# Ordering the Pool clear of the LoRA B staging buffer, which reuses the rope-weight staging area, at the start of the last attention group

A Trainium2 kernel in raw Bass, reviewed for correctness before it was run.

## The reference

~~~python
import numpy as np
import jax
import jax.numpy as jnp
def _softmax(x, axis=-1):
    return jax.nn.softmax(x, axis=axis)
def _gelu(x):
    return jax.nn.gelu(x, approximate=True)
def _silu(x):
    return jax.nn.silu(x)
def _sigmoid(x):
    return jax.nn.sigmoid(x)
def _layernorm(x, axis=-1, eps=1e-05):
    m = jnp.mean(x, axis=axis, keepdims=True)
    v = jnp.var(x, axis=axis, keepdims=True)
    return (x - m) / jnp.sqrt(v + eps)
def _scatter_add(tgt, idx, src, axis=0):
    return tgt.at[idx].add(src)
def _segment_sum(src, seg, n):
    return jax.ops.segment_sum(src, seg, n)
kernel_name = 'mk_recurrent_d1_jaxref_r8_95ae8a'
def setup_inputs(seed: int=0):
    np.random.seed(seed)
    _w = jnp.asarray
    def _L0_attn_setup():
        import jax, jax.numpy as jnp
        import numpy as np
        D_MODEL, N_HEADS, LATENT, ROPE = (512, 128, 64, 64)
        HEAD_DIM = D_MODEL // N_HEADS
        B, S = (2, 128)
        key = jax.random.key(seed)
        ks = jax.random.split(key, 9)
        def w(k, i, o):
            return jax.random.normal(k, (i, o), dtype=jnp.float32) * (1.0 / np.sqrt(i))
        return {'x': jax.random.normal(ks[0], (B, S, D_MODEL), dtype=jnp.float32), 'Wq_down': w(ks[1], D_MODEL, LATENT), 'Wq_up': w(ks[2], LATENT, N_HEADS * HEAD_DIM), 'Wq_rope': w(ks[3], D_MODEL, N_HEADS * ROPE), 'Wkv_down': w(ks[4], D_MODEL, LATENT), 'Wk_up': w(ks[5], LATENT, N_HEADS * HEAD_DIM), 'Wv_up': w(ks[6], LATENT, N_HEADS * HEAD_DIM), 'Wk_rope': w(ks[7], D_MODEL, ROPE), 'Wo': w(ks[8], N_HEADS * HEAD_DIM, D_MODEL)}
    _L0_attn_in = _L0_attn_setup()
    def _L0_ffn_setup():
        import jax, jax.numpy as jnp
        import numpy as np
        LORA_SCALING = 1.0 / 2.0
        def _qlora_linear(x, wq, A, B):
            w = jnp.tile(wq, (1, 4))
            base = x @ w.T
            lora = x @ A.T @ B.T
            return base + lora * LORA_SCALING
        key = jax.random.key(seed)
        ks = jax.random.split(key, 10)
        d, h, r = (512, 1376, 2)
        return {'x': jax.random.normal(ks[0], (16, 1, d), dtype=jnp.float32), 'w1q': jax.random.normal(ks[1], (h, d // 4), dtype=jnp.float32) * 0.02, 'a1': jax.random.normal(ks[2], (r, d), dtype=jnp.float32) * 0.02, 'b1': jax.random.normal(ks[3], (h, r), dtype=jnp.float32) * 0.02, 'w3q': jax.random.normal(ks[4], (h, d // 4), dtype=jnp.float32) * 0.02, 'a3': jax.random.normal(ks[5], (r, d), dtype=jnp.float32) * 0.02, 'b3': jax.random.normal(ks[6], (h, r), dtype=jnp.float32) * 0.02, 'w2q': jax.random.normal(ks[7], (d, h // 4), dtype=jnp.float32) * 0.02, 'a2': jax.random.normal(ks[8], (r, h), dtype=jnp.float32) * 0.02, 'b2': jax.random.normal(ks[9], (d, r), dtype=jnp.float32) * 0.02}
    _L0_ffn_in = _L0_ffn_setup()
    _d = {'L0_attn_x': _L0_attn_in['x'], 'L0_attn_Wq_down': _L0_attn_in['Wq_down'], 'L0_attn_Wq_up': _L0_attn_in['Wq_up'], 'L0_attn_Wq_rope': _L0_attn_in['Wq_rope'], 'L0_attn_Wkv_down': _L0_attn_in['Wkv_down'], 'L0_attn_Wk_up': _L0_attn_in['Wk_up'], 'L0_attn_Wv_up': _L0_attn_in['Wv_up'], 'L0_attn_Wk_rope': _L0_attn_in['Wk_rope'], 'L0_attn_Wo': _L0_attn_in['Wo'], 'L0_ffn_w1q': _L0_ffn_in['w1q'], 'L0_ffn_a1': _L0_ffn_in['a1'], 'L0_ffn_b1': _L0_ffn_in['b1'], 'L0_ffn_w3q': _L0_ffn_in['w3q'], 'L0_ffn_a3': _L0_ffn_in['a3'], 'L0_ffn_b3': _L0_ffn_in['b3'], 'L0_ffn_w2q': _L0_ffn_in['w2q'], 'L0_ffn_a2': _L0_ffn_in['a2'], 'L0_ffn_b2': _L0_ffn_in['b2']}
    _x0 = _d['L0_attn_x']
    _d['L0_attn_x'] = jax.random.normal(jax.random.fold_in(jax.random.key(seed), 1), (8, 256, 512), dtype=_x0.dtype)
    del _x0
    return _d
def reference(L0_attn_x, L0_attn_Wq_down, L0_attn_Wq_up, L0_attn_Wq_rope, L0_attn_Wkv_down, L0_attn_Wk_up, L0_attn_Wv_up, L0_attn_Wk_rope, L0_attn_Wo, L0_ffn_w1q, L0_ffn_a1, L0_ffn_b1, L0_ffn_w3q, L0_ffn_a3, L0_ffn_b3, L0_ffn_w2q, L0_ffn_a2, L0_ffn_b2):
    def _L0_attn_ref(x, Wq_down, Wq_up, Wq_rope, Wkv_down, Wk_up, Wv_up, Wk_rope, Wo):
        import jax, jax.numpy as jnp
        import numpy as np
        D_MODEL, N_HEADS, LATENT, ROPE = (512, 128, 64, 64)
        HEAD_DIM = D_MODEL // N_HEADS
        B, S = (2, 128)
        b, s, _ = x.shape
        c_q = x @ Wq_down
        c_kv = x @ Wkv_down
        q_c = (c_q @ Wq_up).reshape(b, s, N_HEADS, HEAD_DIM)
        q_r = (x @ Wq_rope).reshape(b, s, N_HEADS, ROPE)
        k_c = (c_kv @ Wk_up).reshape(b, s, N_HEADS, HEAD_DIM)
        v_c = (c_kv @ Wv_up).reshape(b, s, N_HEADS, HEAD_DIM)
        k_r = x @ Wk_rope
        scale = jnp.asarray((HEAD_DIM + ROPE) ** 0.5, x.dtype)
        scores = (jnp.einsum('bqhd,bkhd->bhqk', q_c, k_c) + jnp.einsum('bqhd,bkd->bhqk', q_r, k_r)) / scale
        attn = jax.nn.softmax(scores, axis=-1)
        out = jnp.einsum('bhqk,bkhd->bqhd', attn, v_c)
        out = out.reshape(b, s, N_HEADS * HEAD_DIM)
        return out @ Wo
    def _L0_ffn_ref(x, w1q, a1, b1, w3q, a3, b3, w2q, a2, b2):
        import jax, jax.numpy as jnp
        import numpy as np
        LORA_SCALING = 1.0 / 2.0
        def _qlora_linear(x, wq, A, B):
            w = jnp.tile(wq, (1, 4))
            base = x @ w.T
            lora = x @ A.T @ B.T
            return base + lora * LORA_SCALING
        gate = jax.nn.silu(_qlora_linear(x, w1q, a1, b1))
        up = _qlora_linear(x, w3q, a3, b3)
        return _qlora_linear(gate * up, w2q, a2, b2)
    x = L0_attn_x
    xn = _layernorm(x, axis=-1)
    s = _L0_attn_ref(xn, L0_attn_Wq_down, L0_attn_Wq_up, L0_attn_Wq_rope, L0_attn_Wkv_down, L0_attn_Wk_up, L0_attn_Wv_up, L0_attn_Wk_rope, L0_attn_Wo)
    g = _silu(_L0_ffn_ref(xn, L0_ffn_w1q, L0_ffn_a1, L0_ffn_b1, L0_ffn_w3q, L0_ffn_a3, L0_ffn_b3, L0_ffn_w2q, L0_ffn_a2, L0_ffn_b2))
    x = x + s * g
    return x
_drawn_inputs = setup_inputs
def setup_inputs(seed=0):
    import zlib
    import numpy as np
    out = dict(_drawn_inputs(seed))
    spreads = {}
    factors = {}
    for name, (base, spread) in spreads.items():
        noise = np.random.default_rng([zlib.crc32(name.encode()), seed]).standard_normal(out[name].shape)
        drawn = base * np.exp(spread * noise) if base else spread * noise
        out[name] = jnp.asarray(drawn.astype(out[name].dtype))
    for name, factor in factors.items():
        out[name] = (out[name] * factor).astype(out[name].dtype)
    return out
~~~

## The kernel before

This version failed with a data race:

~~~text
RaceCondition: Single-core race (core 0)
WRITE(b13_raw) without proper synchronization with prior op READ(w_stage) which is Pool instruction #717, but this WRITE is only synchronized with Pool instructions through #716.
Prior Instruction I-2559 :  PL TensorTensor out=[dt.float32r@wl_set+1024:[[2048, 128], [1, 512]]] in=[dt.float32@w_stage_set:[[1024, 128], [1, 512]], dt.float32r@wh_set+1024:[[2048, 128], [1, 512]]] op=AluOpType.subtract  update:S[w_ready]++1
Current Instruction I-2579 :  PL Memset out=[dt.float32@b13_raw_set:[[768, 128], [1, 768]]] mode=Const constant=0  update:S[b_zero]++1
  F
~~~

Parts that the change does not touch are left out, as marked.

~~~python
import concourse.bass as bass
from concourse import mybir
from contextlib import ExitStack
F32 = mybir.dt.float32
F32R = mybir.dt.float32r
ALU = mybir.AluOpType
ACT = mybir.ActivationFunctionType
AX = mybir.AxisListType
B, S, D = 8, 256, 512
T = B * S
H, HD, LAT, ROPE = 128, 4, 64, 64
KD = D // 128
GH, SH = 16, 4
G, NS = H // GH, GH // SH
PH = 2
G2 = H // (PH * NS)
NBP = B // 2
NT = G2 * NBP
SCALE = float(HD + ROPE) ** -0.5
FF = 1376
RANK = 2
FB = FF // 4
FR = [128, 128, FB - 256]
CH = 512
NC = T // CH
NE = 12
NST = 6
EPS = 1e-5
AT_PROBS, AT_W, AT_P, AT_KC, AT_CIN, AT_SLOTS, AT_KX = 65536, 98304, 118784, 136192, 152576, 154624, 195584
def region(nc, offset, *tensors):
    ctx = ExitStack()
    with ctx:
        if offset:
            ctx.enter_context(nc.sbuf_tensor(f"below_{tensors[0][0]}", [128, offset // 4], F32))
        return [ctx.enter_context(nc.sbuf_tensor(name, shape, dt)) for name, shape, dt in tensors]
class AttentionSemaphores:
    def __init__(self, sem, ct_lo):
        self.ct_lo = ct_lo
        self.proj_done = sem("proj_done")
        self.ct_in = [sem(f"ct_in{s}") for s in range(NS)]
        self.st_done = sem("st_done")
        self.av_done = sem("av_done")
        self.o_evac = sem("o_evac")
        self.o_stored = sem("o_stored")
def hold(eng, passed, semaphore, value):
    eng.wait_ge(semaphore, value)
    eng.sem_inc(passed, 1)
def wait(eng, semaphore, value):
    if not (isinstance(value, int) and value <= 0):
        eng.wait_ge(semaphore, value)
def over_chunks(eng, body):
    body(0)
    with eng.Fori(1, NC) as c:
        body(c)
def over_chunks_more(eng, body):
    body(0, True)
    with eng.Fori(1, NC - 1) as c:
        body(c, True)
    body(NC - 1, False)
def load_w(sp, w_stage, wq_rope, g, s, w_staged):
    sp.dma_start(w_stage[:, s % 2, :, :],
                 wq_rope[bass.ds(g // 2, 1), s].rearrange("o p (k a n) -> (o p) k a n", k=KD, a=2)
                 [:, :, bass.ds(g % 2, 1), :].rearrange("p k a n -> p k (a n)")).then_inc(w_staged[s % 2], 16)
def tiles_stored(eng, stored, tiles):
    for i in range(NST):
        uses = [u // NST + 1 for u in tiles if u % NST == i]
        if uses:
            eng.wait_ge(stored[i], 16 * max(uses))
def load_c(sp, c_dram, c_in, g, bp, c_loaded):
    for a in range(2):
        sp.dma_start(c_in[64 + 32 * a:96 + 32 * a, :],
                     c_dram[a, bass.ds(32 * g, 32), bp * CH:(bp + 1) * CH]).then_inc(c_loaded, 16)
def load_attention(sp, o_dram, dst, n, c, loaded):
    for kt in range(KD):
        sp.dma_start(dst[:, kt, :],
                     o_dram[4 * kt:4 * kt + 4, :, bass.ds(c * CH, CH)]
                     .rearrange("g (e r) n -> (g e) r n", e=PH)[:, 16 * n:16 * n + 16, :]).then_inc(loaded, 16)
def attn_ffn_layer(nc, x, wq_down, wq_up, wq_rope, wkv_down, wk_up, wv_up, wk_rope, wo,
                   w1qT, a1T, b1T, w3qT, a3T, b3T, w2qT, a2T, b2T, out):
    v_dram = nc.dram_tensor("v_scratch", [T, H * HD], F32, kind="Internal").ap()
    c_dram = nc.dram_tensor("c_scratch", [2, H * HD, T], F32, kind="Internal").ap()
    o_dram = nc.dram_tensor("o_scratch", [G2, 64, T], F32, kind="Internal").ap()
    r_dram = nc.dram_tensor("r_scratch", [H, CH], F32, kind="Internal").ap()
    x_tok = x.rearrange("b s d -> (b s) d").rearrange("(n p) d -> p n d", p=128)
    out_tok = out.rearrange("b s d -> (b s) d").rearrange("(n p) d -> p n d", p=128)
    top = ExitStack()
    with top:
        def sb(ctx, name, shape, dt=F32):
            return ctx.enter_context(nc.sbuf_tensor(name, shape, dt))
        def sem(name):
            return top.enter_context(nc.semaphore(name))
        passed = sem("passed")
        stored = [sem(f"tile_stored{i}") for i in range(NST)]
        c_loaded = sem("c_loaded")
        ct_hi = sem("ct_hi")
        ct_lo = sem("ct_lo")
        ct_copy = sem("ct_copy")
        w_staged = [sem(f"w_staged{s}") for s in range(2)]
        w_hi = sem("w_hi")
        w_ready = sem("w_ready")
        at_sems = AttentionSemaphores(sem, ct_lo)
        lora_raw, = region(nc, AT_KX, ("lora_raw", [64, T], F32))
        room = ExitStack()
        with room:
            xh = sb(room, "xh", [128, KD, T], F32R)
            xl = sb(room, "xl", [128, KD, T], F32R)
            probs = sb(room, "probs", [128, NS, 2, 2, PH * S])
            w_stage = sb(room, "w_stage", [128, 2, KD, PH * ROPE])
            wh = sb(room, "wh", [128, NS, KD, PH * ROPE], F32R)
            wl = sb(room, "wl", [128, NS, KD, PH * ROPE], F32R)
            stage = sb(room, "stage", [128, NST, CH])
            sb(room, "behind_stage", [128, 1152])
            ident = sb(room, "ident", [128, 128])
            kc = sb(room, "kc", [128, T], F32R)
            krlh = sb(room, "krlh", [128, T], F32R)
            c_in = sb(room, "c_in", [128, CH])
            project_inputs(nc, sb, sem, passed, x_tok, wq_down, wkv_down, wk_rope, a1T, a3T, wv_up, wq_up, wk_up, v_dram, c_dram,
                           xh, xl, kc, krlh, c_in, ident, w_stage, wh, wl, wq_rope, w_staged, w_hi, w_ready, probs, stage,
                           stored, c_loaded, ct_hi, ct_lo, ct_copy, lora_raw)
            parts = attention(nc, sb, sem, at_sems, passed, xh, xl, kc, krlh, c_in, probs, w_stage, wh, wl, wq_rope,
                              w_staged, w_hi, w_ready, ident, v_dram, c_dram, o_dram, stored, c_loaded, ct_hi, ct_lo,
                              ct_copy)
        ends = finish(nc, sb, at_sems, passed, sem, x_tok, xh, xl, parts[5], lora_raw, ident, stored, o_dram, r_dram, wo, w1qT, b1T, w3qT,
                      b3T, w2qT, a2T, b2T, out_tok)
        block = top.enter_context(nc.Block())
        @block.sync
        def _(sp):
            head, tail, rest = ends[0]
            parts[0](sp, head, tail)
            rest(sp)
        @block.gpsimd
        def _(pool):
            head, tail, rest = ends[1]
            parts[1](pool, head, tail)
            rest(pool)
        @block.scalar
        def _(act):
            head, tail, rest = ends[2]
            parts[2](act, head, tail)
            rest(act)
        @block.vector
        def _(dve):
            head, tail, rest = ends[3]
            parts[3](dve, head, tail)
            rest(dve)
        @block.tensor
        def _(pe):
            head, tail, rest = ends[4]
            parts[4](pe, head, tail)
            rest(pe)
def project_inputs(nc, sb, sem, passed, x_tok, wq_down, wkv_down, wk_rope, a1T, a3T, wv_up, wq_up, wk_up, v_dram, c_dram,
                   xh, xl, kc, krlh, c_in, ident, w_stage, wh, wl, wq_rope, w_staged, w_hi, w_ready, probs, stage,
                   stored, c_loaded, ct_hi, ct_lo, ct_copy, lora_raw):
    NTL = CH // 128
    krh = kc[0:64, :]
    x_in = probs[:, :, :, :, :].rearrange("p a b c n -> p (a b c n)").rearrange("p (t d) -> p t d", d=D)
    ctx = ExitStack()
    with ctx:
        xn = sb(ctx, "xn", [128, NTL, D])
        stats = sb(ctx, "stats", [128, T // 128, 6])
        mv = sb(ctx, "mv", [128, T // 128, 2])
        var = sb(ctx, "var", [128, T // 128])
        std = sb(ctx, "std", [128, T // 128])
        rs = sb(ctx, "rs", [128, 4, T // 128])
        ws = sb(ctx, "ws", [128, KD, 256])
        a_raw = sb(ctx, "a_raw", [128, KD, 2 * RANK])
        wsh = sb(ctx, "wsh", [128, KD, 256], F32R)
        wsl = sb(ctx, "wsl", [128, KD, 256], F32R)
        uph = sb(ctx, "uph", [128, 3, D], F32R)
        upl = sb(ctx, "upl", [128, 3, D], F32R)
        cs = sb(ctx, "cs", [128, 2, CH], F32R)
        up_raw = stage[:, 0:3, :]
        tp = [ctx.enter_context(nc.psum_tensor(f"tp{i}", [128, 512], F32)) for i in range(2)]
        cp = ctx.enter_context(nc.psum_tensor("cp", [128, CH], F32))
        kp = ctx.enter_context(nc.psum_tensor("kp", [128, CH], F32))
        ev = [ctx.enter_context(nc.psum_tensor(f"ev{i}", [128, 512], F32)) for i in range(4)]
        a_loaded = sem("a_loaded")
        a_zero = sem("a_zero")
        a_copied = sem("a_copied")
        krh_copied = sem("krh_copied")
        lora_done = sem("lora_raw_done")
        x_loaded = [sem(f"x_loaded{i}") for i in range(NTL + NC - 1)]
        small_loaded = sem("small_loaded")
        up_loaded = sem("up_loaded")
        zeroed = sem("zeroed")
        ident_ready = sem("ident_ready")
        ws_hi = sem("ws_hi")
        ws_ready = sem("ws_ready")
        up_hi = sem("up_hi")
        up_lo = sem("up_lo")
        dve_step = sem("dve_step")
        var_ready = sem("var_ready")
        std_ready = sem("std_ready")
        xn_ready = sem("xn_ready")
        transposed = sem("transposed")
        xh_done = sem("xh_done")
        xl_done = sem("xl_done")
        c_done = sem("c_done")
        kr_done = sem("kr_done")
        c_hi = sem("c_hi")
        c_lo = sem("c_lo")
        krh_done = sem("krh_done")
        krl_done = sem("krl_done")
        ev_done = sem("ev_done")
        act_tiles = sem("act_tiles")
        dve_tiles = sem("dve_tiles")
        def by_vector(u):
            return u % NE % 2 == 1 if u // NE == NC - 1 else u % NE in (3, 8)
        def wait_tile(eng, u):
            done = sum(by_vector(v) == by_vector(u) for v in range(u + 1))
            eng.wait_ge(dve_tiles if by_vector(u) else act_tiles, done)
        def by_launch(t, a, j):
            return t[:, a, :].rearrange("p (g s j r) -> p g s j r", g=G, s=NS, j=2)[:, :, :, j, :]
        def by_group(t, a, j):
            return t[:, a, :].rearrange("p (g j s r) -> p g j s r", g=G, s=NS, j=2)[:, :, j, :, :]
        block = ctx.enter_context(nc.Block())
        @block.sync
        def _(sp):
            for i in range(NTL):
                sp.dma_start(x_in[:, i, :], x_tok[:, i, :]).then_inc(x_loaded[i], 16)
            sp.dma_start(ws[:, :, 0:64], wq_down.rearrange("(k p) n -> p k n", p=128)).then_inc(small_loaded, 16)
            sp.dma_start(ws[:, :, 64:128], wkv_down.rearrange("(k p) n -> p k n", p=128)).then_inc(small_loaded, 16)
            sp.dma_start(ws[:, :, 128:192], wk_rope.rearrange("(k p) n -> p k n", p=128)).then_inc(small_loaded, 16)
            for n, a in enumerate((a1T, a3T)):
                sp.dma_start(a_raw[:, :, RANK * n:RANK * (n + 1)],
                             a.rearrange("(k p) n -> p k n", p=128)).then_inc(a_loaded, 16)
            sp.dma_start(x_in[:, NTL:2 * NTL, :], x_tok[:, NTL:2 * NTL, :]).then_inc(x_loaded[NTL], 16)
            for a, w_up in enumerate((wq_up, wk_up, wv_up)):
                for lo in (0, 64):
                    sp.dma_start(up_raw[lo:lo + 64, a, :], w_up).then_inc(up_loaded, 16)
            for c in range(2, NC):
                sp.dma_start(x_in[:, c * NTL:(c + 1) * NTL, :],
                             x_tok[:, c * NTL:(c + 1) * NTL, :]).then_inc(x_loaded[NTL + c - 1], 16)
            for s in range(2):
                load_w(sp, w_stage, wq_rope, 0, s, w_staged)
            for c in range(NC):
# ... lines 237 to 249 left out
                if c < 2:
                    sp.wait_ge(w_ready, c + 1)
                    load_w(sp, w_stage, wq_rope, 0, c + 2, w_staged)
                if c == 0:
# ... lines 254 to 257 left out
        def _(pool):
# ... lines 259 to 280 left out
            for s in range(NS):
                pool.wait_ge(w_staged[s % 2], 16 * (s // 2 + 1))
                nc.gpsimd.tensor_copy(wh[:, s], w_stage[:, s % 2]).then_inc(w_hi, 1)
                pool.wait_ge(w_hi, s + 1)
                nc.gpsimd.tensor_tensor(wl[:, s], w_stage[:, s % 2], wh[:, s], ALU.subtract).then_inc(w_ready, 1)
            pool.wait_ge(w_ready, NS)
            pool.wait_ge(ct_hi, 1)
            c = kc[64:128, :].rearrange("p (i n) -> p i n", i=4)
# ... lines 289 to 342 left out
        def _(dve):
# ... lines 344 to 405 left out
            for c in range(NC):
                chunk(c)
                if c == 1:
                    dve.wait_ge(ct_hi, 1)
                    nc.vector.tensor_tensor(kc[64:128, 2 * CH:3 * CH], c_in[64:128, :], kc[64:128, 0:CH],
                                            ALU.subtract).then_inc(ct_lo, 1)
        @block.tensor
        def _(pe):
# ... lines 414 to 463 left out
def attention(nc, sb, sem, at_sems, passed, xh, xl, kc, krlh, c_in, probs, w_stage, wh, wl, wq_rope, w_staged, w_hi,
              w_ready, ident, v_dram, c_dram, o_dram, stored, c_loaded, ct_hi, ct_lo, ct_copy):
    KC = 64 + 3 * HD * PH
    STEPS = NBP * NS
    ctx = ExitStack()
    with ctx:
# ... lines 470 to 480 left out
        st = ctx.enter_context(nc.psum_tensor("st", [128, 2, 2, PH * S], F32))
        sx = ctx.enter_context(nc.psum_tensor("sx", [128, 2, 512], F32))
        pj = ctx.enter_context(nc.psum_tensor("pj", [128, 2 * S], F32))
        ob = ctx.enter_context(nc.psum_tensor("ob", [128, 2, S], F32))
        slot_zeroed = sem("slot_zeroed")
        k1_filled = sem("k1_filled")
        vx_filled = sem("vx_filled")
        proj_done = at_sems.proj_done
        qh_done = sem("qh_done")
        ql_done = sem("ql_done")
        s2_done = sem("s2_done")
        k_ready = sem("k_ready")
        ct_in = at_sems.ct_in
        smax_done = sem("smax_done")
        red_done = sem("red_done")
        mt_done = sem("mt_done")
        mrow_ready = sem("mrow_ready")
        mrow_in = [sem(f"mrow_in{i}") for i in range(2)]
        st_done = at_sems.st_done
        exp_done = sem("exp_done")
        v_loaded = sem("v_loaded")
        vx_ready = sem("vx_ready")
        av_done = at_sems.av_done
        o_evac = at_sems.o_evac
        o_stored = at_sems.o_stored
        class At:
            def __init__(self, g, first, last):
                self.g, self.first, self.last = g, first, last
            def live(self, k):
# ... lines 510 to 514 left out
        def groups(eng, body, head, tail):
            at = At(0, True, False)
            for k in range(STEPS):
                body(at, k)
                head(eng, k)
            with eng.Fori(1, G2 - 1) as g:
                at = At(g, False, False)
                for k in range(STEPS):
                    body(at, k)
            at = At(G2 - 1, False, True)
            for k in range(STEPS + 7):
                body(at, k)
                tail(eng, k)
        def sync(sp, head, tail):
            def load_content(at, k):
# ... lines 530 to 536 left out
                if s == 0:
                    hold(sp, passed, ct_hi, at.turn(k) + 1)
                    hold(sp, passed, ct_lo, at.turn(k) + 1)
                    hold(sp, passed, ct_copy, 2 * at.turn(k) + 2)
                sp.dma_start(k1[64:KC, s, :, :].bitcast(F32),
# ... lines 542 to 573 left out
            def stage_w(g, s, ready):
                hold(sp, passed, w_ready, ready)
                load_w(sp, w_stage, wq_rope, g, s, w_staged)
            def body(at, k):
# ... lines 578 to 593 left out
        def gpsimd(pool, head, tail):
# ... lines 595 to 627 left out
            def refill(g, s):
                hold(pool, passed, w_hi, g * NS + s + 1)
                nc.gpsimd.tensor_tensor(wl[:, s], w_stage[:, s % 2], wh[:, s], ALU.subtract).then_inc(w_ready, 1)
            for s in range(NS):
                nc.gpsimd.memset(k1[64:96, s].bitcast(F32), -1.0).then_inc(k1_filled, 1)
# ... lines 633 to 677 left out
        def vector(dve, head, tail):
            def content_lo(parity, t):
                c = content[parity % 2]
                dve.wait_ge(ct_hi, t + 1)
                nc.vector.tensor_tensor(c[:, 2, :], c_in[64:128, :], c[:, 0, :], ALU.subtract).then_inc(ct_lo, 1)
            def maxima(at, k, half):
                p, i = (k // 2) % 2, k % 2
# ... lines 685 to 710 left out
        def tensor(pe, head, tail):
# ... lines 712 to 765 left out
            def project(at, k):
                s, v = k % NS, at.step(k)
                ts = slice((k // NS) * CH, (k // NS + 1) * CH)
                pe.wait_ge(w_ready, NS * at.g + s + 1)
                if at.live(k - 1):
                    pe.wait_ge(ql_done, 2 * v)
# ... lines 772 to 797 left out
def finish(nc, sb, at_sems, passed, sem, x_tok, xh, xl, lora, lora_raw, ident, stored, o_dram, r_dram, wo, w1qT, b1T, w3qT, b3T,
           w2qT, a2T, b2T, out_tok):
    NR = len(FR)
    NI = CH // 128
    MT = 11
    LR = 4 * RANK + 4
    PIECE = (32, 32, FR[2] - 64)
# ... lines 805 to 827 left out
    with banks:
        gp = [banks.enter_context(nc.psum_tensor(f"gp{i}", [128, CH], F32)) for i in range(2)]
        up = [banks.enter_context(nc.psum_tensor(f"up{i}", [128, CH], F32)) for i in range(2)]
        zp = banks.enter_context(nc.psum_tensor("zp", [128, CH], F32))
        yp = [banks.enter_context(nc.psum_tensor("yp", [128, D], F32)), zp]
        ap = [banks.enter_context(nc.psum_tensor(f"ap{i}", [128, D], F32)) for i in range(2)]
# ... lines 834 to 862 left out
    b2_masked = sem("b2_masked")
    b2_done = sem("b2_done")
    den_loaded = sem("den_loaded")
    recip = sem("recip")
    r_stored = sem("r_stored")
    den_spread = sem("den_spread")
    num_loaded = sem("num_loaded")
    xt_loaded = [sem(f"xt_loaded{i}") for i in range(2)]
    on_done = sem("on_done")
    oh_done = sem("oh_done")
    ol_done = sem("ol_done")
    gate_done = sem("gate_done")
    up_done = sem("up_done")
    silu_done = sem("silu_done")
    hid_done = sem("hid_done")
    zmm_done = sem("zmm_done")
    zh_done = sem("zh_done")
    zt_done = sem("zt_done")
    z_done = sem("z_done")
    hs_step = sem("hs_step")
    hh_done = sem("hh_done")
    hl_done = sem("hl_done")
    y_done = sem("y_done")
    g_done = sem("g_done")
    a_done = sem("a_done")
    prod_done = sem("prod_done")
    res_done = sem("res_done")
    out_stored = [sem(f"out_stored{i}") for i in range(2)]
    def starting(c):
        return isinstance(c, int) and c == 0
    def projected(k):
        return (G2 - 1) * NBP * NS + k + 1
    def load_den(sp, c):
        sp.dma_start(den1[:, :], o_dram[:, :, bass.ds(c * CH, CH)].rearrange("g (e n s r) t -> (g e) n s r t", e=PH, n=2, r=HD)
                     [:, 1, :, 0, :]).then_inc(den_loaded, 16)
    def spread_den(sp):
        for kt in range(KD):
            sp.dma_start(den[:, kt, :], r_dram[32 * kt:32 * kt + 32, :].unsqueeze(1).broadcast_to([32, HD, CH])
                         ).then_inc(den_spread, 16)
    def load_num(sp, c):
        for kt in range(KD):
            sp.dma_start(num[:, kt, :],
                         o_dram[4 * kt:4 * kt + 4, :, bass.ds(c * CH, CH)]
                         .rearrange("g (e r) n -> (g e) r n", e=PH)[:, 0:16, :]).then_inc(num_loaded, 16)
    def sync_tail(sp, k):
        if 2 <= k < 8:
            n, half = (k - 2) // 2, k % 2
            if k == 2:
                sp.wait_ge(b_zero, 1)
            for w, src in enumerate((b1T, b3T)):
                r = 32 * (2 * w + half) + 4 * n + 2 * w
                b13_rows = b13_raw[r:r + RANK, :].rearrange("p (i f) -> p i f", i=2)
                sp.dma_start(b13_rows[:, :, 0:FB],
                             src.rearrange("p (i h f) -> p i h f", i=2, h=2)[:, :, half, :]).then_inc(b_loaded, 16)
                for j in (0, 2) if half == 0 else (1,):
                    sp.dma_start(b13_rows[:, j // 2, 352:352 + PIECE[j]],
                                 src[:, 3 * FB + 256 + 32 * j:3 * FB + 256 + 32 * j + PIECE[j]]).then_inc(b_loaded, 16)
        if k in (5, 9):
            w = (k - 5) // 4
            src = (w1qT, w3qT)[w]
            raw = x_raw[:, :, w * CH:(w + 1) * CH]
            sp.wait_ge(pad_zero, w + 1)
            sp.dma_start(raw[:, :, 0:FB], src.rearrange("p (j f) -> p j f", j=4)).then_inc(w13_loaded[w], 16)
            sp.dma_start(raw[:, 0:2, 352:384],
                         src[:, 3 * FB + 256:3 * FB + 320].rearrange("p (j f) -> p j f", j=2)).then_inc(w13_loaded[w], 16)
            sp.dma_start(raw[:, 2, 352:352 + PIECE[2]], src[:, 3 * FB + 320:4 * FB]).then_inc(w13_loaded[w], 16)
        if k == 12:
            sp.wait_ge(at_sems.ct_lo, NT)
            sp.wait_ge(at_sems.o_stored, 32 * (NT - 3))
            load_den(sp, 0)
        if k == 13:
            sp.wait_ge(at_sems.proj_done, projected(11))
            sp.dma_start(wo_raw, wo.rearrange("(k p) n -> p k n", p=128)).then_inc(wo_loaded, 16)
        if k == 17:
            for landed in at_sems.ct_in:
                sp.wait_ge(landed, 48 * NT)
            sp.dma_start(lora[64:128, :].bitcast(F32), lora[0:64, :].bitcast(F32)).then_inc(lora_copied, 16)
            sp.wait_ge(recip, 2)
            sp.dma_start(r_dram[:, :], den1[:, :]).then_inc(r_stored, 16)
        if k == 18:
            load_num(sp, 0)
            sp.wait_ge(r_stored, 16)
            spread_den(sp)
            sp.dma_start(w2_raw[:, 0:2, :], w2qT[0:256, :].rearrange("(k p) n -> p k n", p=128)).then_inc(w2_loaded, 16)
            sp.dma_start(w2_raw[0:FR[2], 2, :], w2qT[256:FB, :]).then_inc(w2_loaded, 16)
            sp.wait_ge(ab2_zero, 2)
            for r in range(NR):
                sp.dma_start(a2[0:FR[r], r, :, 0:RANK],
                             a2T.rearrange("(j p) n -> p j n", j=4)[128 * r:128 * r + FR[r], :, :]).then_inc(a2_loaded, 16)
            for j in range(4):
                for n in range(3):
                    sp.dma_start(b2_raw[32 * j + RANK * n:32 * j + RANK * (n + 1), :], b2T).then_inc(b2_loaded, 16)
    def sync_rest(sp):
        def chunk(c, more):
            def load_xt(i):
                sp.dma_start(xt[:, i % 2, :], x_tok[:, bass.ds(c * NI + i, 1), :]
                             .rearrange("p a d -> p (a d)")).then_inc(xt_loaded[i % 2], 16)
            wait(sp, res_done, c * NI)
            load_xt(0)
            load_xt(1)
            if more:
                load_den(sp, c + 1)
                hold(sp, passed, ol_done, (c + 1) * KD)
                load_num(sp, c + 1)
                hold(sp, passed, recip, c + 3)
                sp.dma_start(r_dram[:, :], den1[:, :]).then_inc(r_stored, 16)
            for i in range(NI):
                hold(sp, passed, res_done, c * NI + i + 1)
                sp.dma_start(out_tok[:, bass.ds(c * NI + i, 1), :].rearrange("p a d -> p (a d)"),
                             res[:, i % 2, :]).then_inc(out_stored[i % 2], 16)
                if i + 2 < NI:
                    load_xt(i + 2)
                if i == 0 and more:
                    hold(sp, passed, r_stored, 16 * (c + 2))
                    spread_den(sp)
        sp.wait_ge(at_sems.av_done, NS * NT)
        sp.wait_ge(at_sems.o_stored, 32 * NT)
        sp.wait_ge(r_stored, 16)
        over_chunks_more(sp, chunk)
        for i in range(2):
            sp.wait_ge(out_stored[i], 16 * NC * NI // 2)
    def pool_head(pool, k):
        if k == 1:
            tiles_stored(pool, stored, range(NC * NE))
        if 1 <= k < 15:
            for n in (2 * k - 2, 2 * k - 1):
                c, n = n // 7, n % 7
                cs = slice(c * CH, (c + 1) * CH)
                terms = [xx[:, kt, cs] for kt in range(KD) for xx in (xh, xl)]
                if n:
                    pool.wait_ge(s_step, 7 * c + n)
                nc.gpsimd.tensor_tensor(s_raw[:, cs], s_raw[:, cs] if n else terms[0], terms[n + 1],
                                        ALU.add).then_inc(s_step, 1)
    def pool_tail(pool, k):
        if k == 1:
            nc.gpsimd.memset(b13_raw[:, :], 0.0).then_inc(b_zero, 1)
        if k in (4, 8):
            w = k // 4 - 1
            pool.wait_ge(at_sems.proj_done, projected(4 * w + 3))
            nc.gpsimd.memset(x_raw[:, :, w * CH + FB:w * CH + 384], 0.0).then_inc(pad_zero, 1)
        if k == 16:
            pool.wait_ge(at_sems.proj_done, projected(15))
            nc.gpsimd.memset(a2[:, :, :, :], 0.0).then_inc(ab2_zero, 1)
            nc.gpsimd.memset(b2_raw, 0.0).then_inc(ab2_zero, 1)
    def pool_rest(pool):
        def normalise(c, kt):
            if kt == 0:
                hold(pool, passed, num_loaded, (c + 1) * 16 * KD)
                hold(pool, passed, den_spread, (c + 1) * 16 * KD)
            nc.gpsimd.tensor_tensor(num[:, kt, :], num[:, kt, :], den[:, kt, :], ALU.mult).then_inc(on_done, 1)
        def chunk(c):
            for kt in range(KD):
                normalise(c, kt)
            if starting(c):
                pool.wait_ge(a2_loaded, 16 * NR)
                for n in (1, 2):
                    nc.gpsimd.tensor_copy(a2[:, :, :, RANK * n:RANK * (n + 1)], a2[:, :, :, 0:RANK]).then_inc(a2_done, 1)
            for i in range(NI):
                hold(pool, passed, xt_loaded[i % 2], 16 * (c * (NI // 2) + i // 2 + 1))
                hold(pool, passed, prod_done, c * NI + i + 1)
                nc.gpsimd.tensor_tensor(res[:, i % 2, :], res[:, i % 2, :], xt[:, i % 2, :], ALU.add).then_inc(res_done, 1)
        over_chunks(pool, chunk)
    def act_head(act, k):
        if k in (3, 6, 9, 12):
            c = k // 3 - 1
            wait(act, lora_done, c)
            nc.scalar.activation(lora_hi[:, :], lora_raw[:, c * CH:(c + 1) * CH], ACT.Copy).then_inc(lora_hi_done, 1)
        if k in (5, 9, 13, 15):
            c = (5, 9, 13, 15).index(k)
            act.wait_ge(s_step, 7 * c + 7)
            nc.scalar.activation(sh[:, c * CH:(c + 1) * CH], s_raw[:, c * CH:(c + 1) * CH], ACT.Copy).then_inc(sh_done, 1)
    def act_tail(act, k):
        if k in (9, 10, 11):
            i = k - 9
            act.wait_ge(b_loaded, 16 * 30)
            wait(act, b_done, i)
            nc.scalar.activation(b13_hi[:, :], b13_raw[:, 256 * i:256 * i + 256], ACT.Copy, scale=0.5).then_inc(b_hi_done, 1)
        if k in (8, 12):
            w = k // 4 - 2
            act.wait_ge(w13_loaded[w], 48)
            for j in (0, 2):
                nc.scalar.activation(weight(xh, w)[:, j:j + 2, :], weight(x_raw, w)[:, j:j + 2, :],
                                     ACT.Copy).then_inc(w13_hi, 1)
        if k in (15, 16):
            j = 2 * (k - 15)
            act.wait_ge(wo_loaded, 16)
            nc.scalar.activation(woh[:, j:j + 2, :], wo_raw[:, j:j + 2, :], ACT.Copy).then_inc(wo_hi, 1)
        if k == 20:
            nc.scalar.activation(spare[:, :], mk[:, :], ACT.Silu)
    def act_rest(act):
        def hi_part(c, r):
            n = FR[r]
            act.wait_ge(hs_step, (c * NR + r) * 3 + 3)
            if r == 0:
                wait(act, y_done, c * NI)
            nc.scalar.activation(hh[0:n, r, :], hsum[0:n, 1, :], ACT.Copy).then_inc(hh_done, 1)
        def weights_hi(m):
            if m == 6:
                act.wait_ge(w2_loaded, 32)
                nc.scalar.activation(w2h[:, 0:2, :], w2_raw[:, 0:2, :], ACT.Copy).then_inc(w2_hi, 1)
                nc.scalar.activation(w2h[0:FR[2], 2, :], w2_raw[0:FR[2], 2, :], ACT.Copy).then_inc(w2_hi, 1)
            if m == 8:
                act.wait_ge(b2_loaded, 16 * 12)
                nc.scalar.activation(zh[:, :], b2_raw, ACT.Copy, scale=0.5).then_inc(b2_hi, 1)
        def chunk(c):
            for m in range(MT):
                r = m // 4
                act.wait_ge(gate_done, c * MT + m + 1)
                if m >= 2:
                    act.wait_ge(hid_done, c * MT + m - 1)
                else:
                    wait(act, hid_done, c * MT)
                nc.scalar.activation(gate[:, m % 2, :], gp[m % 2][:, :], ACT.Silu).then_inc(silu_done, 1)
                if m % 4 == 0 and r > 0:
                    hi_part(c, r - 1)
                if starting(c):
                    weights_hi(m)
                if 5 <= m < 5 + KD:
                    act.wait_ge(on_done, c * KD + m - 4)
                    if m == 5:
                        wait(act, a_done, c * NI)
                    nc.scalar.activation(oh[:, m - 5, :], num[:, m - 5, :], ACT.Copy).then_inc(oh_done, 1)
            hi_part(c, NR - 1)
            act.wait_ge(zmm_done, (c + 1) * NR)
            if starting(c):
                act.wait_ge(b2_done, 1)
            else:
                act.wait_ge(z_done, c)
            nc.scalar.activation(zh[:, :], zp[:, :], ACT.Copy).then_inc(zh_done, 1)
            for i in range(NI):
                act.wait_ge(y_done, c * NI + i + 1)
                if i >= 2:
                    act.wait_ge(prod_done, c * NI + i - 1)
                else:
                    wait(act, prod_done, c * NI)
                nc.scalar.activation(gt[:, i % 2, :], yp[i % 2][:, :], ACT.Silu).then_inc(g_done, 1)
        over_chunks(act, chunk)
    def vector_head(dve, k):
        if k == 2:
            for n, (lo, hi, scale) in enumerate(((8, 12, 1.0), (4, 8, 0.5), (4, 6, 1.0), (2, 4, 0.5))):
                nc.vector.tensor_reduce(mk[:, 2 * n:2 * n + 1],
                                        ident[:, :].rearrange("p (j c) -> p j c", j=4)[:, :, lo:hi],
                                        axis=AX.XY, op=ALU.add).then_inc(m_step, 1)
                dve.wait_ge(m_step, 3 * n + 1)
                nc.vector.tensor_scalar(mk[:, 2 * n + 1:2 * n + 2], mk[:, 2 * n:2 * n + 1], -2.0, 1.0,
                                        ALU.mult, ALU.add).then_inc(m_step, 1)
                dve.wait_ge(m_step, 3 * n + 2)
                nc.vector.tensor_scalar(mk[:, 2 * n:2 * n + 1], mk[:, 2 * n:2 * n + 1], scale, None,
                                        ALU.mult).then_inc(m_step, 1)
            dve.wait_ge(m_step, 12)
        if k in (4, 7, 10, 13):
            c = k // 3 - 1
            cs = slice(c * CH, (c + 1) * CH)
            dve.wait_ge(lora_hi_done, c + 1)
            nc.vector.tensor_scalar(lora_raw[:, cs], lora_raw[:, cs], mk[0:64, 0:1], None, ALU.mult).then_inc(lora_masked, 1)
            dve.wait_ge(lora_masked, c + 1)
            nc.vector.scalar_tensor_tensor(out=lora[0:64, cs], in0=lora_hi[:, :], scalar=mk[0:64, 1:2],
                                           in1=lora_raw[:, cs], op0=ALU.mult, op1=ALU.add).then_inc(lora_done, 1)
        if k in (6, 11, 14, 15):
            c = (6, 11, 14, 15).index(k)
            cs = slice(c * CH, (c + 1) * CH)
            dve.wait_ge(sh_done, c + 1)
            nc.vector.tensor_tensor(sl[:, cs], s_raw[:, cs], sh[:, cs], ALU.subtract).then_inc(sl_done, 1)
    def vector_tail(dve, k):
        if k in (12, 13, 14):
            i = k - 12
            cs = slice(256 * i, 256 * i + 256)
            dve.wait_ge(b_hi_done, i + 1)
            nc.vector.tensor_scalar(b13_raw[:, cs], b13_raw[:, cs], mk[:, 2:3], None, ALU.mult).then_inc(b_masked, 1)
            dve.wait_ge(b_masked, i + 1)
            nc.vector.scalar_tensor_tensor(out=b13[:, cs], in0=b13_hi[:, :], scalar=mk[:, 3:4], in1=b13_raw[:, cs],
# ... lines 1134 to 1223 left out
    def tensor_rest(pe):
        def chunk(c):
# ... lines 1226 to 1261 left out
            def attn_out(i):
# ... lines 1263 to 1266 left out
                if starting(c) and i == 0:
                    pe.wait_ge(wo_lo, 2)
                    pe.wait_ge(at_sems.o_evac, NT)
                for k in range(KD):
                    for n, (o, w) in enumerate(((oh, woh), (oh, wol), (ol, woh))):
# ... lines 1272 to 1318 left out
_INS = ["x", "Wq_down", "Wq_up", "Wq_rope", "Wkv_down", "Wk_up", "Wv_up", "Wk_rope", "Wo"]
_FFN = ["w1q", "a1", "b1", "w3q", "a3", "b3", "w2q", "a2", "b2"]
def kernel(**inputs):
# ... lines 1322 to 1327 left out
    def give(name, a):
        a = _np.ascontiguousarray(a)
        arrays[name] = a
        args[name] = nc.dram_tensor(name, a.shape, _mybir.dt.from_np(a.dtype), kind="ExternalInput").ap()
# ... lines 1332 to 1341 left out
    out = nc.dram_tensor("out_dram", shape, _mybir.dt.float32, kind="ExternalOutput").ap()
# ... lines 1343 to 1350 left out
~~~

## The change

The tail of the attention phase prepares FFN weights in SBUF that attention no longer needs. `b13_raw` takes over the `w_stage` area, so its clear must come after the last residual subtraction that reads `w_stage`. The change hands `w_ready` to the finish phase through `AttentionSemaphores`. Pool now waits for all `NS * G2` weight residuals before it clears `b13_raw`.

~~~diff
--- before.py
+++ after.py
@@ -33,10 +33,10 @@
         if offset:
             ctx.enter_context(nc.sbuf_tensor(f"below_{tensors[0][0]}", [128, offset // 4], F32))
         return [ctx.enter_context(nc.sbuf_tensor(name, shape, dt)) for name, shape, dt in tensors]
 class AttentionSemaphores:
-    def __init__(self, sem, ct_lo):
-        self.ct_lo = ct_lo
+    def __init__(self, sem, ct_lo, w_ready):
+        self.ct_lo, self.w_ready = ct_lo, w_ready
         self.proj_done = sem("proj_done")
         self.ct_in = [sem(f"ct_in{s}") for s in range(NS)]
         self.st_done = sem("st_done")
         self.av_done = sem("av_done")
@@ -97,9 +97,9 @@
         ct_copy = sem("ct_copy")
         w_staged = [sem(f"w_staged{s}") for s in range(2)]
         w_hi = sem("w_hi")
         w_ready = sem("w_ready")
-        at_sems = AttentionSemaphores(sem, ct_lo)
+        at_sems = AttentionSemaphores(sem, ct_lo, w_ready)
         lora_raw, = region(nc, AT_KX, ("lora_raw", [64, T], F32))
         room = ExitStack()
         with room:
             xh = sb(room, "xh", [128, KD, T], F32R)
@@ -994,8 +994,9 @@
                 nc.gpsimd.tensor_tensor(s_raw[:, cs], s_raw[:, cs] if n else terms[0], terms[n + 1],
                                         ALU.add).then_inc(s_step, 1)
     def pool_tail(pool, k):
         if k == 1:
+            pool.wait_ge(at_sems.w_ready, NS * G2)
             nc.gpsimd.memset(b13_raw[:, :], 0.0).then_inc(b_zero, 1)
         if k in (4, 8):
             w = k // 4 - 1
             pool.wait_ge(at_sems.proj_done, projected(4 * w + 3))
~~~

## The check

The check is the build for the chip, then a run in the instruction-level simulator with its race detector on. The run must end, and the outputs must be finite and agree with the reference within bounds. The ways it can end:

A. it passes
B. a data race: two accesses to the same memory (SBUF, PSUM or DRAM) that nothing orders, a PSUM bank conflict among them
C. a semaphore race: a wait that different increments can meet, or an increment or clear that is not ordered with a wait and can change what the wait sees
D. deadlock or hang: instructions wait on each other for ever, whether the build finds the cycle, the simulator stops, or the run times out
E. NaN or inf turns up in an output or on the way
F. wrong values: finite, but they differ from the reference by more than the check allows
G. a read of memory that was never written or still holds another tile's data, or an access out of bounds
H. the build refuses the kernel: no space, an operand or instruction that the hardware rules do not allow, or a check of the builder such as low-precision accumulation
I. the chip stops the program with an error

## The review, before the run

**The reported conflict.** `w_stage` starts at 65536 + 32768 = 98304 bytes per partition, which is `AT_W`, and holds two slots of 2048 bytes. `b13_raw` is 768 fp32 values, 3072 bytes. If it starts at `AT_W`, as the report suggests, it covers slot 0 and half of slot 1. The reader in the report writes `wl` at element 1024, so it is the `s = 2` residual reading slot 0. The `s = 3` residual reads slot 1 and needs the same protection. Program order on Pool is not completion. The Trainium skill's GPSIMD Engine Reference says a following Pool instruction is not held back by the previous one's completion, so a semaphore wait is the right remedy.

**Count of `w_ready`.** `project_inputs` increments it `NS` = 4 times. `refill(g, s)` increments it once after `hold(pool, passed, w_hi, g * NS + s + 1)`. Groups 1 to 15 give 60 more, so the total is 64 = `NS * G2`. PE's `pe.wait_ge(w_ready, NS * at.g + s + 1)` reaches the same 64 at g = 15, s = 3. All increments come from Pool, and the wait asks for the full total, so no subset of increments can satisfy it. Both slots are covered.

**Can Pool wait for itself?** This place deserves the least trust. `groups` runs `body(at, k)` before `tail(eng, k)`. The wait at k = 1 is safe only if `refill(15, 3)` was issued in or before body step 1; otherwise Pool hangs.
- The call site is not shown. `wh[:, s]` and `wl[:, s]` are last used by the previous group at step 12 + s and needed again at step s, so a refill near step s − 2 is natural. That would put s = 2 near step 0 and s = 3 near step 1.
- The report places the s = 2 residual 20 instruction numbers before the clear. This fits roughly two short Pool steps with the s = 3 refill between them.
- The old code cleared at k = 1 relying on Pool order, which makes sense only if the last refill came first.
- Once that refill is issued, its `w_hi` hold has already passed, so the new wait depends on nothing later.

**Other users of `w_stage`.** The DMA into a slot precedes the hi copy, and `w_hi` precedes each residual. Waiting for residual 64 therefore orders the loads and hi copies as well.

**Downstream of the clear.** SP does `sp.wait_ge(b_zero, 1)` at k = 2 before the `b13_raw` loads, so it inherits Pool's wait. There are 3 × (6 + 4) = 30 of these DMAs, matching `act.wait_ge(b_loaded, 16 * 30)`. Row starts are 32·(2w + half) + 4n + 2w, so the last row is 107. The row pairs are disjoint, and 352 + 32 = 384 fits each half. If `b13_hi` occupies the remaining 1024 bytes of slot 1, ACT reaches it only after `b_loaded`, hence after the new wait.

**Tail code the failed run never reached.**
- The `x_raw` pads wait for `projected(3)` and `projected(7)`. SP then waits `pad_zero`, and ACT waits `w13_loaded`. This orders the PE reads.
- Pool's early reads of `xh` and `xl` in `pool_head` are far behind the point (#716) that the report already shows as synchronised.
- `load_den` waits `ct_lo` at 64 and `o_stored` at 32·61, which covers the last group's first chunk.
- The `a2` and `b2_raw` clears wait for `projected(15)`. That also implies every `wl` write, because PE waited `w_ready`.
- `spread_den` follows `r_stored`. `load_num` for the next chunk follows `ol_done`.
- `b13`, `num`, `den` and `w2_raw` have placements that are not shown. They are the main source of a second race.

**Numerics, shapes and build.** The change adds one wait on a semaphore built before `AttentionSemaphores(sem, ct_lo, w_ready)`. No operand, layout, allocation or arithmetic changes. Uninitialised rows of `b13_raw` are still cleared before the full-width activation.

Chances: A 0.66, B 0.17, C 0.03, D 0.06, E 0.01, F 0.03, G 0.02, H 0.01, I 0.01.

Forecast: A.

## The result

The version deadlocked.

~~~text
DeadlockException: Deadlock detected!
simulate(): machine quiescent with 22 timeline(s) still parked — deadlock:
  core 0 I-1824: parked on SemWait { wait: SyncWait { sync_type: semaphore, id: 170, ant_name: Some("mrow_ready"), wait_mode: sem_ge_imm, wait_value: Some(125), wait_reg: None }, receive_overhead_ns: 0 }
  core 0 I-2674: parked on SemWait { wait: SyncWait { sync_type: semaphore, id: 120, ant_name: Some("st_done"), wait_mode: sem_ge_imm, wait_value: Some(498), wait_reg: None }, receive_overhead_ns: 8 }
  core 0 I-3465: parked on SemWait { wait: SyncWait { sync_type: semaphore, id: 186, ant_name: Some("b_done"), wait_mode: sem_ge_imm, wait_value: Some(1), wait_reg: None }, receive_overhead_ns: 8 }
  core 0 I-3467: parked on DeviceAcquire { device: Engine { engine: Activation, component: WAIT_STAGE }, role: OTHER, parts: DeviceParts { mask: 65535, mode: 0 } }
  core 0 I-3468: parked on DeviceAcquire { device: Engine { engine: Activation, component: WAIT_STAGE }, role: OTHER, parts: DeviceParts { mask: 65535, mode: 0 } }
  core 0 I-3470: parked on DeviceAcquire { device: Engine { engine: Activation, component: WAIT_STAGE }, role: OTHER, parts: DeviceParts { mask: 65535, mode: 0 } }
  core 0 I-3472: parked on DeviceAcquire { device: Engine { engine: Activation, component: WAIT_STAGE }, role: OTHER, parts: DeviceParts { mask: 65535, mode: 0 } }
  core 0 I-3474: parked on DeviceAcquire { device: Engine { engine: Activation, component: WAIT_STAGE }, role: OTHER, parts: DeviceParts { mask: 65535, mode: 0 } }
  core 0 I-4391: parked on SemWait { wait: SyncWait { sync_type: semaphore, id: 163, ant_name: Some("qh_done"), wait_mode: sem_ge_imm, wait_value: Some(501), wait_reg: None }, receive_overhead_ns: 7 }
  core 0 I-4393: parked on DeviceAcquire { device: Engine { engine: DVE, component: WAIT_STAGE }, role: OTHER, parts: DeviceParts { mask: 65535, mode: 0 } }
  core 0 I-4394: parked on DeviceAcquire { device: Engine { engine: DVE, component: WAIT_STAGE }, role: OTHER, parts: DeviceParts { mask: 65535, mode: 0 } }
  core 0 I-4396: parked on DeviceAcquire { device: Engine { engine: DVE, component: WAIT_STAGE }, role: OTHER, parts: DeviceParts { mask: 65535, mode: 0 } }
  core 0 I-4398: parked on DeviceAcquire { device: Engine { engine: DVE, component: WAIT_STAGE }, role: OTHER, parts: DeviceParts { mask: 65535, mode: 0 } }
  core 0 I-4400: parked on DeviceAcquire { device: Engine { engine: DVE, component: WAIT_STAGE }, role: OTHER, parts: DeviceParts { mask: 65535, mode: 0 } }
[cut]
~~~

## The repair

A later version passed the same check. Against the failing version:

~~~diff
--- before.py
+++ after.py
@@ -1027,20 +1027,20 @@
         if k in (3, 6, 9, 12):
             c = k // 3 - 1
             wait(act, lora_done, c)
             nc.scalar.activation(lora_hi[:, :], lora_raw[:, c * CH:(c + 1) * CH], ACT.Copy).then_inc(lora_hi_done, 1)
         if k in (5, 9, 13, 15):
             c = (5, 9, 13, 15).index(k)
             act.wait_ge(s_step, 7 * c + 7)
             nc.scalar.activation(sh[:, c * CH:(c + 1) * CH], s_raw[:, c * CH:(c + 1) * CH], ACT.Copy).then_inc(sh_done, 1)
     def act_tail(act, k):
-        if k in (9, 10, 11):
-            i = k - 9
+        if k in (9, 13, 15):
+            i = (9, 13, 15).index(k)
             act.wait_ge(b_loaded, 16 * 30)
             wait(act, b_done, i)
             nc.scalar.activation(b13_hi[:, :], b13_raw[:, 256 * i:256 * i + 256], ACT.Copy, scale=0.5).then_inc(b_hi_done, 1)
         if k in (8, 12):
             w = k // 4 - 2
             act.wait_ge(w13_loaded[w], 48)
             for j in (0, 2):
                 nc.scalar.activation(weight(xh, w)[:, j:j + 2, :], weight(x_raw, w)[:, j:j + 2, :],
                                      ACT.Copy).then_inc(w13_hi, 1)
@@ -1119,20 +1119,20 @@
             dve.wait_ge(lora_masked, c + 1)
             nc.vector.scalar_tensor_tensor(out=lora[0:64, cs], in0=lora_hi[:, :], scalar=mk[0:64, 1:2],
                                            in1=lora_raw[:, cs], op0=ALU.mult, op1=ALU.add).then_inc(lora_done, 1)
         if k in (6, 11, 14, 15):
             c = (6, 11, 14, 15).index(k)
             cs = slice(c * CH, (c + 1) * CH)
             dve.wait_ge(sh_done, c + 1)
             nc.vector.tensor_tensor(sl[:, cs], s_raw[:, cs], sh[:, cs], ALU.subtract).then_inc(sl_done, 1)
     def vector_tail(dve, k):
-        if k in (12, 13, 14):
-            i = k - 12
+        if k in (11, 14, 17):
+            i = k // 3 - 3
             cs = slice(256 * i, 256 * i + 256)
             dve.wait_ge(b_hi_done, i + 1)
             nc.vector.tensor_scalar(b13_raw[:, cs], b13_raw[:, cs], mk[:, 2:3], None, ALU.mult).then_inc(b_masked, 1)
             dve.wait_ge(b_masked, i + 1)
             nc.vector.scalar_tensor_tensor(out=b13[:, cs], in0=b13_hi[:, :], scalar=mk[:, 3:4], in1=b13_raw[:, cs],
                                            op0=ALU.mult, op1=ALU.add).then_inc(b_done, 1)
         if k in (9, 10, 12, 13):
             n = (9, 10, 12, 13).index(k)
             w, j = n // 2, 2 * (n % 2)
~~~

## Which parts matter

Each of these was run through the same check:

- only the part of the repair at lines 1036 to 1037 (from `if k in (9, 10, 11):`) of the failing version: deadlocked, as before
- only the part of the repair at lines 1128 to 1129 (from `if k in (12, 13, 14):`) of the failing version: deadlocked, as before

## Why

**The fault.** The low and high split of `b13` passes three chunks of 256 columns between ACT and DVE through one buffer, `b13_hi`. The two tails are keyed to steps of the last group that contradict each other.

- ACT runs `if k in (9, 10, 11):` with `i = k - 9`. It calls `wait(act, b_done, i)` and then writes `b13_hi`.
- DVE runs `if k in (12, 13, 14):` with `i = k - 12`. It waits `b_hi_done` at `i + 1`, reads `b13_hi`, and increments `b_done` (that increment is printed in the repair's context).

**Order in code.** `groups` runs `body(at, k)` and then `tail(eng, k)`. ACT's wait for `b_done` ≥ 1 (i = 1) stands in its step-10 tail, before its bodies of steps 11 and later. The first `b_done` increment stands in DVE's step-12 tail, after DVE's bodies up to step 12. So ACT at step 10 waits for DVE's step-12 tail. The next pair repeats this: ACT at 11 waits for DVE at 13.

**The message.** I-3465 is parked on `b_done` with value 1. The only printed wait with that value is i = 1, k = 10. Five instructions behind it hold at the Activation wait stage. I-4391 is parked on `qh_done` ≥ 501, with DVE instructions behind it.

`projected(k)` counts one projection per step, 240 before the last group. If `qh_done` rises twice per projection, as `pe.wait_ge(ql_done, 2 * v)` suggests for its partner, then 501 = 2 × 250 + 1. That is the first half of projection 10 of the last group. DVE needs it before it can reach the `b_done` increment, while ACT will not go on without that increment.

The line that increments `qh_done` is left out. That it depends on ACT work after the step-10 tail is inferred from the stall. The waits on `mrow_ready` and `st_done` look like followers of the same stop.

**The added wait is not the cause.** `pool.wait_ge(at_sems.w_ready, NS * G2)` passed. ACT got beyond `act.wait_ge(b_loaded, 16 * 30)`, those loads follow `b_zero`, and `b_zero` follows that wait. The line also remains in the version that passes. The conflicting steps were already there; the earlier run stopped at the race first.

**The repair.** ACT moves to steps 9, 13, 15 and DVE to 11, 14, 17 (`k // 3 - 3` gives 0, 1, 2). The handover now runs ACT 9, DVE 11, ACT 13, DVE 14, ACT 15, DVE 17. Every wait points to an earlier step of the other engine. This cures the cycle: the `b_hi_done` and `b_done` waits all remain.

The runs of parts show that both hunks are needed, and the step numbers agree.

- ACT hunk alone: `b_done` 1 and 2 come from DVE steps 12 and 13, before ACT's 13 and 15. But DVE's step-14 tail waits `b_hi_done` 3, which ACT makes in its step-15 tail. The direction is reversed, and the pair at step 13 has no slack.
- DVE hunk alone: ACT at step 10 still waits for DVE at 11, and ACT at 11 for DVE at 14.

Both runs deadlocked. Where each one stopped is not printed, so these are readings of the code.

**Not settled.** The exact route from ACT's stop to `qh_done` 501 is not shown. Nor is whether every shift is necessary: keeping DVE's first step at 12 would still fit the order 9, 12, 13, 14, 15, 17 (not run).

## On a chip

A chip should hang too. Two engines waiting on semaphores that neither can raise is what the Trainium skill's Debugging Trainium Hangs calls an unsatisfiable set of waits, and TensorE: Matmul & The Clock Gate describes the ScalarE and VectorE queues as strict FIFO, so no engine instruction behind the wait could slip past. No chip run is shown.

## The review in hindsight

The review's count of `w_ready` and its conclusion about the new wait held: the wait passed, and the run went on to ACT's `b_done` wait.

It opened "Tail code the failed run never reached", the right heading, but listed the pads, `load_den` and the clears and left out the `b13` split. It named `b13_hi` only in "ACT reaches it only after `b_loaded`, hence after the new wait", and did not follow `b_done`. The handover of chunks 1 and 2 was taken as sound without a check.

The printed lines were enough to raise the alarm. `b13_hi[:, :]` is written whole by ACT at k = 9, 10, 11. DVE reads `in0=b13_hi[:, :]` at k = 12, 13, 14. One buffer cannot be rewritten at step 10 while its first reader stands at step 12, unless ACT waits two steps ahead for DVE. `wait(act, b_done, i)` in ACT's tail is that wait. The `b_done` increment itself and the `qh_done` producer were left out, so the closed cycle could not be proved. Still, the step numbers deserved more than 0.06 for a deadlock, and its largest doubt, a second race from unseen placements, was not what happened.

## What to carry to other kernels

When work is spread over numbered steps of several in-order engines, write each handover as a chain of (engine, step) and check that no wait points to a later step of the other engine, in both directions; where both sides stand in the same step, compare their order within it. The writes and reads of a single buffer passed back and forth must alternate, so compare the steps of both sides; moving only one side can leave or create a wait that points forward, as the step numbers of both partial repairs here do, and both still deadlocked. When a fix gets past a failure that stopped the run early, trace all the code behind that point, since that run did not test it.
